# A change to a kernel

A Trainium2 kernel in raw Bass. Each change is traced through the code before it is run; then its result is given, and at the end why.

## The inputs

From the reference program:

~~~python
kernel_name = 'mk_sandwich_d2_jaxref_r8_1e046e'
~~~

The reference program's inputs, by name, type and shape:

~~~text
L0_attn_x: float32 [2, 512, 256]
L0_attn_wq: float32 [256, 256]
L0_attn_wk: float32 [64, 256]
L0_attn_wv: float32 [64, 256]
L0_attn_wo: float32 [256, 256]
L0_ffn_W1: float32 [1024, 256]
L0_ffn_W2: float32 [256, 1024]
L0_ffn_W3: float32 [1024, 256]
L1_attn_Wk: float32 [256, 256]
L1_attn_bk: float32 [256]
L1_attn_Wv: float32 [256, 256]
L1_attn_bv: float32 [256]
L1_attn_Wr: float32 [256, 256]
L1_attn_br: float32 [256]
L1_attn_Wo: float32 [256, 256]
L1_attn_bo: float32 [256]
L1_attn_tmk: float32 [256]
L1_attn_tmv: float32 [256]
L1_attn_tmr: float32 [256]
L1_attn_u: float32 [256]
L1_attn_w: float32 [256]
L1_ffn_gate_w: float32 [256, 32]
L1_ffn_wg: float32 [32, 256, 96]
L1_ffn_wu: float32 [32, 256, 96]
L1_ffn_wd: float32 [32, 96, 256]
L1_ffn_sg: float32 [256, 704]
L1_ffn_su: float32 [256, 704]
L1_ffn_sd: float32 [704, 256]
L1_ffn_seg: float32 [256, 1]
~~~

## The kernel

This version passes the check below. Parts that the changes do not touch are left out, as marked.

~~~python
from contextlib import ExitStack, contextmanager
import numpy as np
import concourse.bass as bass
from concourse import mybir
F32 = mybir.dt.float32
F32R = mybir.dt.float32r
BF16 = mybir.dt.bfloat16
U32 = mybir.dt.uint32
I32 = mybir.dt.int32
ALU = mybir.AluOpType
ACT = mybir.ActivationFunctionType
AX = mybir.AxisListType
P = 128
D = 256
DC = D // P
B, T = 2, 512
N = B * T
TILES = N // P
TPB = T // P
# ... lines 20 to 22 left out
HC = HID // P
E, TOPK, F, SF = 32, 4, 96, 704
MC = -(-(E * F + SF) // P)
# ... lines 26 to 32 stand in the diff
QRING, KP, MAX_AT = 4, 32, 33
TMR, TMK, TMV, UK, WD, BK, BV, BR = range(8)
MIXES = (TMK, TMV, TMR)
# ... lines 36 to 40 left out
        self.eng, self.sem, self.n, self.off = eng, sem, 0, 0
    def step(self, ins):
        ins.then_inc(self.sem, 1)
        self.n += 1
        return ins
    def settle(self):
        self.eng.wait_ge(self.sem, self.off + self.n)
    @contextmanager
    def loop(self, count, per):
        before = self.n
# ... lines 51 to 58 left out
def sandwich_kernel(nc, x, consts, wq, wk, wv, wo, w1, w3, w2, mix_w, vecs, bo, route_w, moe_w,
                    select, out):
    ctx = ExitStack()
    with ctx:
        def sem(name):
            return ctx.enter_context(nc.semaphore(name))
# ... lines 65 to 84 left out
        before = sb("before", [P, P], BF16)
        onesb = sb("onesb", [P, P], BF16)
        pad = sb("pad", [P, XW], F32)
# ... lines 88 to 109 left out
        def place(start, *wanted):
            at[0] = start
            made = [sb(*w) for w in wanted]
            return made, at[0]
        region = at[0]
# ... lines 115 to 118 left out
        (probs, o_cols), end = place(
            stage, ("probs", [P, 2, 10, T], F32), ("o_cols", [P, 2, T], F32))
        (kparts1,), _ = place(end - 2 * T * 4, ("kparts1", [64, 2, T], F32R))
# ... lines 122 to 124 left out
        (xn0, cols0_hi, cols0_lo, w2b, wraw), end = place(
            stage, ("xn0", [P, TPB, D], F32), ("cols0_hi", [P, DC, N], F32R),
            ("cols0_lo", [P, DC, N], F32R), ("w2b", [P, HC, D], F32),
            ("wraw", [P, 4, DC * D], F32))
        assert end <= region_end - 2 * T * 4 - 4096
        (qparts0, kparts0, w2a), _ = place(
            region_end, ("qparts0", [P, 2, DC, T], F32R), ("kparts0", [64, 2, T], F32R),
            ("w2a", [P, HC, D], F32))
        (qparts1,), _ = place(att_at, ("qparts1", [P, 2, DC, T], F32R))
        qparts, kparts = (qparts0, qparts1), (kparts0, kparts1)
        (w1hi, w3hi, w1lo, w3lo), half_q = place(
            region, ("w1hi", [P, DC, HID], F32R), ("w3hi", [P, DC, HID], F32R),
            ("w1lo", [P, DC, HID], F32R), ("w3lo", [P, DC, HID], F32R))
        (w1raw, w3raw), _ = place(half_q - 2 * DC * HID * 4, ("w1raw", [P, DC, HID], F32),
                                  ("w3raw", [P, DC, HID], F32))
        (cols_hi, cols_lo, rows, h_hi, h_lo), end = place(
            half_q, ("cols_hi", [P, DC, N], F32R), ("cols_lo", [P, DC, N], F32R),
            ("rows", [P, TILES, XW], F32), ("h_hi", [P, 2, T], F32R), ("h_lo", [P, 2, T], F32R))
        rw_at = end
        (rwraw, sg, hf), end = place(rw_at, ("rwraw", [P, 4, DC, D], F32),
                                     ("sg", [P, 2, T], F32), ("hf", [P, 2, T], F32))
        rwhi_at = end
        (rwhi, rwlo), end = place(rwhi_at, ("rwhi", [P, 4, DC, D], F32R),
                                  ("rwlo", [P, 4, DC, D], F32R))
        mixing = end
        (xT, mix, mixed), mhi_at = place(
            mixing, ("xT", [P, DC, T + 8], F32), ("mix", [P, DC, T], F32),
            ("mixed", [P, 2, DC, T], F32))
        (m_hi, m_lo, iota), end = place(
            mhi_at, ("m_hi", [P, 3, DC, T], F32R),
            ("m_lo", [P, 3, DC, T], F32R), ("iota", [P, E], F32))
        (gate_hi, gate_lo, bo_sb), end = place(
            end, ("gate_hi", [P, DC, RW], F32R), ("gate_lo", [P, DC, RW], F32R),
            ("bo_sb", [P, D], F32))
        (logits, top8, topi, topf, wtop, wsum, eq, mask), end = place(
            end, ("logits", [P, TILES, RW], F32), ("top8", [P, TILES, 8], F32),
# ... lines 161 to 195 stand in the diff
        (num, den), _ = place(mixing + DC * (T + 8 + T) * 4, ("num", [P, DC, T], F32),
                              ("den", [P, DC, T], F32))
        def chunk(c, part):
            return schunk0[:, 0, part, :] if c == 0 else schunks[:, c - 1, part, :]
        ps = ctx.enter_context(nc.psum_tensor("ps", [P, 8, 512], F32))
        q_dram = nc.dram_tensor("q_parts_scratch", (2, D, N), F32).ap()
        k_dram = nc.dram_tensor("k_parts_scratch", (2, 2 * NKV * HD, N), F32).ap()
        m_dram = nc.dram_tensor("max_parts_scratch", (NG, 2, 4, T), F32).ap()
        x_sorted = nc.dram_tensor("x_sorted_scratch", (BLOCKS * P, XW), F32).ap()
        y_slots = nc.dram_tensor("y_slots_scratch", (N * TOPK, D), F32).ap()
# ... lines 206 to 213 left out
        s_dve = sem("vector_order")
# ... lines 215 to 303 left out
        s_sorted = sem("sorted_rows_padded")
        s_const2 = sem("block_constants_ready")
        mask_ready = sem("routing_mask_ready")
        rank_done = sem("routing_ranks_done")
        w_ready = sem("routing_weights_ready")
        dest_ready = sem("destinations_ready")
        dest_cols = sem("rows_carry_destinations")
# ... lines 311 to 316 stand in the diff
        s_wd = sem("expert_down_loaded")
        s_wgu = sem("expert_up_loaded")
        xb_in = [sem(f"block_rows_loaded_{i}") for i in range(XR)]
        bt_done = sem("block_transposed")
        bt_copied = sem("block_columns_copied")
        bu_done = sem("block_up_done")
        b_silu = sem("block_silu_done")
        b_mul = sem("block_gated")
        bh_done = sem("block_hidden_transposed")
        bh_copied = sem("block_hidden_copied")
        bd_done = sem("block_down_done")
        by_ready = sem("block_rows_out")
        y_out = [sem(f"block_rows_scattered_{i}") for i in range(YR)]
        yc_in = [sem(f"slots_loaded_{i}") for i in range(TILES)]
# ... lines 331 to 366 left out
        SCAN_STEPS = [(0, 0), (1, 0), (0, 1), (0, 2), (0, 3), (1, 1), (0, 4), (1, 2), (1, 3),
                      (1, 4)]
        def z_bank(part, b):
# ... lines 370 to 375 stand in the diff
            for b in range(B):
                sp.dma_start(xa[:, b * TPB:(b + 1) * TPB, :],
                             x_rows[:, b * TPB:(b + 1) * TPB, :]).then_inc(s_x[b], 16)
                if b == 0:
                    sp.dma_start(ident[:], consts[:, 0:P]).then_inc(s_const, 16)
            for n, w in enumerate((wq, wk, wv, wo)):
                cols = w.shape[1]
                sp.dma_start(wraw[:, n, 0:DC * cols],
# ... lines 384 to 399 left out
            def load_k(b, first, last):
                sp.wait_ge(k_spilled, 32 * (b + 1))
                for rg in range(2):
                    for j in range(2):
                        sp.dma_start(
# ... lines 405 to 409 left out
                            .then_inc(k_rest if first else k_in[b], 16)
# ... lines 411 to 470 left out
            sp.dma_start(gate_raw[:, :, :], route_w.rearrange("(k p) o -> p k o", p=P))\
                .then_inc(s_tail, 16)
# ... lines 473 to 482 stand in the diff
                else:
                    sp.wait_ge(w2_lo_done, 2)
# ... lines 485 to 490 left out
            sp.dma_start(
                wd[0:F, :, :],
                moe_w.rearrange("v p f -> (v p) f")[0:E * F, 2 * D:3 * D]
                .rearrange("(e f) d -> f e d", f=F)).then_inc(s_wd, 16)
            def load_up(k):
                for w in range(2):
                    sp.dma_start(
                        wgu[:, k, w, :].rearrange("p (v f) -> p v f", f=P),
                        moe_w[0:FIRST_SHARED, :, w * D + k * P:w * D + (k + 1) * P]
                        .rearrange("v p f -> p v f")).then_inc(s_wgu, 16)
# ... lines 501 to 504 left out
            sp.wait_ge(x_scattered, 16 * TOPK * TILES)
            for i in range(BLOCKS):
# ... lines 507 to 514 stand in the diff
                sp.dma_start(
                    ycomb[:, t, :, :].rearrange("p j d -> p (j d)"),
                    y_slots.rearrange("(t p j) d -> t p (j d)", p=P, j=TOPK)[t])\
# ... lines 518 to 524 left out
        def _(pool):
# ... lines 526 to 529 left out
            def late_constants():
                pool.memset(pad[:, 0:D], 0.0).then_inc(s_pad, 1)
                pool.memset(pad[:, D:D + TOPK], -1.0).then_inc(s_pad, 1)
                pool.memset(pad[:, D + TOPK:XW], NOWHERE).then_inc(s_pad, 1)
                pool.memset(onesb[:, :], 1.0).then_inc(s_const2, 1)
# ... lines 535 to 559 left out
            pool.memset(q_ring[:, :, :, :].bitcast(U32), 0).then_inc(s_ready, 1)
# ... lines 561 to 575 left out
            pool.tensor_tensor(w2lo[:, :, :], w2b[:, :, :], w2hi[:, :, :].bitcast(F32),
                               ALU.subtract).then_inc(butterfly, 1)
# ... lines 578 to 581 left out
            def hide(par, first, last, column, width):
                tiles = probs[:, par, first:last, :].rearrange("p u (b c) -> p (u b) c", c=width)
                tiles = tiles[:, :, column:column + P]
                pool.affine_select(
                    out=tiles, in_=tiles, compare_op=ALU.is_ge, fill=0.0, base=0,
                    pattern=[[0, GQ], [1, P]], channel_multiplier=-1).then_inc(hidden, 1)
            def slot(n, par, pair):
# ... lines 589 to 597 left out
                if has(n, 0):
# ... lines 599 to 604 left out
                    pool.tensor_tensor(m3[:, par, :, 1, :], pairs,
                                       m3[:, par, :, 0, :].bitcast(F32),
                                       ALU.subtract).then_inc(msplit, 1)
# ... lines 608 to 611 left out
                if after in (0, 1):
                    pool.wait_ge(w2_hi_done, 2)
                    c = slice(after * HC // 2, (after + 1) * HC // 2)
                    pool.tensor_tensor(w2lo[:, c, :], w2a[:, c, :], w2hi[:, c, :].bitcast(F32),
                                       ALU.subtract).then_inc(w2_lo_done, 1)
                if after in (3, 4):
                    raw, hi, lo = ((w1raw, w1hi, w1lo), (w3raw, w3hi, w3lo))[after - 3]
                    pool.wait_ge(w13_hi, after - 2)
                    for k in range(DC):
                        pool.tensor_tensor(lo[:, k, :], raw[:, k, :], hi[:, k, :].bitcast(F32),
                                           ALU.subtract).then_inc(w13_lo, 1)
# ... lines 623 to 632 left out
            pool.tensor_tensor(rwlo[:, :, :, :], rwraw[:, :, :, :], rwhi[:, :, :, :].bitcast(F32),
                               ALU.subtract).then_inc(rw_lo, 1)
            pool.wait_ge(s_tail, 48)
            chain.step(pool.tensor_copy(gate_hi[:, :, :], gate_raw[:, :, :]))
            chain.settle()
            pool.tensor_tensor(gate_lo[:, :, :], gate_raw[:, :, :], gate_hi[:, :, :].bitcast(F32),
# ... lines 639 to 647 stand in the diff
                for k in range(DC):
                    pool.wait_ge(mix_hi, (3 * b + q) * DC + k + 1)
                    pool.tensor_tensor(m_lo[:, q, k, :], mixed[:, (3 * b + q) % 2, k, :],
                                       m_hi[:, q, k, :].bitcast(F32), ALU.subtract)\
                        .then_inc(mix_lo, 1)
            def chunk_low(c):
                pool.wait_ge(m_hi_ready, c + 1)
                pool.tensor_tensor(chunk(c, 1), sraw[:, c % 2, :], chunk(c, 0).bitcast(F32),
                                   ALU.subtract).then_inc(m_lo_ready, 1)
            def scatter(u):
                pool.wait_ge(dest_ready, u // TPB + 1)
                pool.wait_ge(dest_cols, u // TPB + 1)
                for j in range(TOPK):
                    pool.indirect_dma_start(
                        out=x_sorted, out_offset=bass.IndirectOffsetOnAxis(
                            ap=dest[:, u, j:j + 1], axis=0),
# ... lines 664 to 668 left out
            power(8)
            chunk_low(0)
            for n in range(9, 12):
# ... lines 672 to 678 stand in the diff
            power(13)
            for u in range(2, TILES):
                scatter(u)
            for i in range(BLOCKS):
                pool.wait_ge(ids_ready, i + 1)
                pool.wait_ge(by_ready, i + 1)
                pool.indirect_dma_start(
                    out=y_slots, out_offset=bass.IndirectOffsetOnAxis(
                        ap=ids[:, i:i + 1], axis=0),
                    in_=yblk[:, i % YR, :], in_offset=None, bounds_check=N * TOPK - 1,
                    oob_is_err=False).then_inc(y_out[i % YR], 16)
# ... lines 690 to 692 left out
        def _(dve):
            chain = Chain(dve, s_dve)
            def rows_of_batch(b):
# ... lines 696 to 702 left out
                for t in range(TPB):
                    u = b * TPB + t
                    dve.tensor_scalar(xn0[:, t, :], xa[:, u, :], rstd[:, u:u + 1], nmr[:, u:u + 1],
                                      ALU.mult, ALU.add).then_inc(ln_rows, 1)
# ... lines 707 to 713 left out
            for b in range(B):
# ... lines 715 to 722 left out
                dve.tensor_scalar(ve[:, h], mv[:, h, 1], LN_EPS, None, ALU.add).then_inc(ln_var, 1)
# ... lines 724 to 726 left out
            for n in range(4):
                cols = DC * (64 if n in (1, 2) else D)
# ... lines 729 to 737 left out
            dve.scalar_tensor_tensor(qsc[:, :], wsc[:, 0:1], float(np.float32(HD) ** -0.5),
                                     wsc[:, 1:2], ALU.mult, ALU.mult).then_inc(s_scale, 1)
# ... lines 740 to 771 left out
            def out_stats(part, b):
# ... lines 773 to 790 left out
                if part == 0:
                    dve.tensor_scalar(ve[:, h], mv[:, h, 1], so2[:, 0:1], LN_EPS,
                                      ALU.mult, ALU.add).then_inc(ln_var, 1)
# ... lines 794 to 796 left out
            def out_apply(part, b):
# ... lines 798 to 808 left out
                for t in range(b * TPB, (b + 1) * TPB):
                    z = (rows[:, t, 0:D] if part == 2 else xa[:, t, :] if part == 3
                         else z_tile(part, b, t - b * TPB))
                    dve.scalar_tensor_tensor(new[:, t, :], z, rstd[:, t:t + 1], old[:, t, :],
                                             ALU.mult, ALU.add).then_inc(z_read, 1)
# ... lines 814 to 822 left out
            def in_apply(part, b):
# ... lines 824 to 829 left out
                for t in range(b * TPB, (b + 1) * TPB):
                    dve.tensor_scalar(rows[:, t, 0:D], new[:, t, :], rstd[:, t:t + 1],
                                      nmr[:, t:t + 1], ALU.mult, ALU.add).then_inc(rows_ready, 1)
            def split_low(turn, b):
                for k in range(DC):
                    dve.wait_ge(cols_h, DC * TURNS[turn, b] + k + 1)
                    dve.tensor_tensor(cols_lo[:, k, b * T:(b + 1) * T],
                                      ps[:, col_bank(turn, b, k), :],
                                      cols_hi[:, k, b * T:(b + 1) * T].bitcast(F32),
                                      ALU.subtract).then_inc(cols_l, 1)
            def slot(n, par, pair):
                for u, (qt, hp, nh) in enumerate(ROWS):
# ... lines 842 to 866 left out
                    if u == DIV_AT and has(n, 4) and n % 2:
# ... lines 868 to 873 left out
                        for two in range(2):
                            at = (g - 1 + two) % 4 * 32
                            dve.tensor_tensor(
# ... lines 877 to 880 left out
                                ALU.mult).then_inc(att_ready, 1)
# ... lines 882 to 894 left out
            def mlp_unit(u):
# ... lines 896 to 905 left out
                dve.tensor_tensor(h_lo[:, par, :], hf[:, par, :], h_hi[:, par, :].bitcast(F32),
                                  ALU.subtract).then_inc(h_lo_done, 1)
# ... lines 908 to 917 left out
            def read_keys(b):
                dve.wait_ge(mix_done, 3 * (b + 1) * DC)
                for m in range(DC):
                    dve.wait_ge(proj_k, 2 * b + m + 1)
                    dve.tensor_scalar(decay[:, m, :], ps[:, 4 + 2 * b + m, :], ubk[:, m:m + 1],
                                      vec[:, WD, m:m + 1], ALU.add, ALU.max).then_inc(k_read, 1)
                    dve.tensor_scalar(gain[:, m, :], ps[:, 4 + 2 * b + m, :], ubw[:, m:m + 1],
                                      0.0, ALU.add, ALU.min).then_inc(k_read, 1)
            def scan(b, m, step):
                if step == 0:
# ... lines 928 to 930 left out
                    dve.scalar_tensor_tensor(num[:, m, :], ps[:, 4 + 2 * b + m, :],
                                             vec[:, BV, m:m + 1], gain[:, m, :], ALU.add,
                                             ALU.mult).then_inc(v_read, 1)
# ... lines 934 to 942 left out
                elif step == 3:
# ... lines 944 to 948 left out
                    dve.scalar_tensor_tensor(den[:, m, :], ps[:, 4 + 2 * b + m, :],
                                             vec[:, BR, m:m + 1], num[:, m, :], ALU.add,
                                             ALU.mult).then_inc(wkv_done, 1)
                else:
                    dve.wait_ge(wkv_hi, 2 * b + m + 1)
                    dve.tensor_tensor(cols_lo[:, m, b * T:(b + 1) * T], den[:, m, :],
                                      cols_hi[:, m, b * T:(b + 1) * T].bitcast(F32),
                                      ALU.subtract).then_inc(wkv_lo, 1)
# ... lines 957 to 997 left out
            def route_top(b):
# ... lines 999 to 1012 left out
                dve.tensor_scalar(wtop[:, h, TOPK], logits[:, h, E], -1.0, None,
                                  ALU.mult).then_inc(route_ex, 1)
# ... lines 1015 to 1025 left out
            def route_weights(b):
                h = slice(b * TPB, (b + 1) * TPB)
                dve.wait_ge(route_exp, b + 1)
                chain.step(dve.tensor_reduce(wsum[:, h, 0], wtop[:, h, 0:TOPK], AX.X, ALU.add))
                chain.step(dve.tensor_scalar(wsum[:, h, 1], wtop[:, h, TOPK], 1.0, None, ALU.add))
                chain.settle()
                chain.step(dve.reciprocal(wsum[:, h, :], wsum[:, h, :]))
                chain.settle()
# ... lines 1034 to 1043 stand in the diff
                chain.step(dve.tensor_copy(blk[:, :], blki[:, :]))
                chain.step(dve.tensor_scalar(before[:, :], hide_cols[:, :], 0.0, None,
# ... lines 1046 to 1051 stand in the diff
                dve.wait_ge(rank_done, b + 1)
# ... lines 1053 to 1064 stand in the diff
                chain.settle()
# ... lines 1066 to 1078 stand in the diff
                    chain.step(dve.tensor_tensor_scan(in1[:, :], onesE[:, :], nb1[:, :],
                                                      in0[:, E - 1:E], ALU.mult, ALU.add))
                    chain.settle()
                    chain.step(dve.tensor_tensor(jump[:, :], in1[:, :], nb1[:, :], ALU.subtract))
                    chain.settle()
                    chain.step(dve.tensor_tensor(jump[:, :], jump[:, :], in0[:, :],
                                                 ALU.subtract))
                    chain.settle()
                    chain.step(dve.tensor_tensor(
                        late[:, :, :], late[:, :, :],
                        jump[:, :].unsqueeze(1).to_broadcast(grid), ALU.mult))
                    chain.settle()
                    chain.step(dve.tensor_tensor(
# ... lines 1092 to 1099 stand in the diff
                    eq[:, :, :, :], eq[:, :, :, :],
                    pos[:, :, :].unsqueeze(2).to_broadcast(shape), ALU.mult))
                chain.settle()
                chain.step(dve.tensor_reduce(destf[:, :, :], eq[:, :, :, :], AX.X, ALU.add))
                chain.settle()
                dve.tensor_copy(rows[:, h, D:D + TOPK], destf[:, :, :]).then_inc(dest_cols, 1)
                dve.tensor_copy(dest[:, h, :], destf[:, :, :]).then_inc(dest_ready, 1)
            def block_experts():
                chain.step(dve.tensor_scalar(blkA[:, :], in0[:, :], blk[:, 0:1], None, ALU.is_le))
                chain.settle()
                chain.step(dve.tensor_reduce(blkB[:, 0:1], blkA[:, :], AX.X, ALU.add))
                chain.settle()
                chain.step(dve.tensor_scalar(blkA[:, :], in1[:, :], blk[:, 0:1], None, ALU.is_le))
                chain.step(dve.tensor_scalar(blkB[:, 1:2], blkB[:, 0:1], float(E), -float(E),
                                             ALU.is_ge, ALU.mult))
                chain.settle()
                chain.step(dve.tensor_reduce(blkB[:, 2:3], blkA[:, :], AX.X, ALU.add))
                chain.step(dve.tensor_tensor(blkB[:, 0:1], blkB[:, 0:1], blkB[:, 1:2], ALU.add))
                chain.settle()
                chain.step(dve.tensor_tensor(blkB[:, 0:1], blkB[:, 0:1], blkB[:, 2:3], ALU.add))
                chain.settle()
# ... lines 1121 to 1127 stand in the diff
                for k in range(DC):
                    dve.wait_ge(mix_hi, (3 * b + q) * DC + k + 1)
                    dve.tensor_tensor(m_lo[:, q, k, :], mixed[:, (3 * b + q) % 2, k, :],
                                      m_hi[:, q, k, :].bitcast(F32), ALU.subtract)\
# ... lines 1132 to 1169 left out
            def block_in(i):
# ... lines 1171 to 1173 left out
                dve.tensor_copy(xcol[:, i % 2, :], ps[:, i % 2, 0:D]).then_inc(bt_copied, 1)
# ... lines 1175 to 1178 left out
            def block_ids(i):
                chain.settle()
                dve.tensor_reduce(ids[:, i:i + 1], xblk[:, i % XR, D:D + TOPK + 1], AX.X, ALU.max)\
                    .then_inc(ids_ready, 1)
            def block_gate(i):
                dve.wait_ge(b_silu, i + 1)
                if i >= 2:
                    dve.wait_ge(bh_done, i - 1)
                dve.tensor_tensor(hb[:, i % 2, :], gb[:, i % 2, :], ps[:, 2 + i % 2, F:2 * F],
                                  ALU.mult).then_inc(b_mul, 1)
            def block_hidden(i):
                dve.wait_ge(bh_done, i + 1)
                if i >= 2:
# ... lines 1192 to 1206 stand in the diff
                for j in range(TOPK):
                    chain.settle()
                    for t in tiles:
                        if j == 0:
                            dve.wait_ge(yc_in[t], 16)
                        ins = dve.scalar_tensor_tensor(
                            xa[:, t, :], ycomb[:, t, j, :], wtop[:, t, j:j + 1],
                            xa[:, t, :], ALU.mult, ALU.add)
                        if j < TOPK - 1:
# ... lines 1216 to 1231 left out
        def _(act):
            def ones_rows(b, rg):
                act.copy(k_all[64 * rg + KP:64 * rg + 64, b * NKV * T:(b + 1) * NKV * T]
                         .rearrange("r (n c) -> r n c", c=P),
                         ones[64 * rg + KP:64 * rg + 64, :].unsqueeze(1)
                         .to_broadcast((64 - KP, NKV * T // P, P))).then_inc(k_ones, 1)
# ... lines 1238 to 1240 left out
            def first_high(b):
                cs = slice(b * T, (b + 1) * T)
                for k in range(DC):
                    act.wait_ge(tr_done, 2 * b + k + 1)
                    act.copy(cols0_hi[:, k, cs], ps[:, 2 * b + k, :]).then_inc(hi_done, 1)
            first_high(0)
            act.wait_ge(s_w, 64)
            for n in range(4):
                cols = DC * (64 if n in (1, 2) else D)
# ... lines 1250 to 1252 left out
            for b in range(B):
# ... lines 1254 to 1256 left out
                act.copy(kparts[b][:, 0, :], ps[0:64, 2 * b, :]).then_inc(k_scaled, 1)
# ... lines 1258 to 1270 left out
            act.copy(w2hi[:, :, :], w2b[:, :, :]).then_inc(butterfly, 1)
# ... lines 1272 to 1276 left out
            def shift(part, b):
# ... lines 1278 to 1280 left out
                for t in range(b * TPB, (b + 1) * TPB):
                    if part == 3:
                        act.wait_ge(z_read, 3 * TILES + t + 1)
# ... lines 1284 to 1286 left out
            def slot(n, par, pair):
                for u in range(2 * CU):
# ... lines 1289 to 1295 left out
                    if u == OC_AT and has(n, 3) and (n - 3) % 2:
# ... lines 1297 to 1301 left out
                        act.copy(o_cols[:, 0, :], ps[:, 7, :]).then_inc(o_copied, 1)
                if n == 1:
# ... lines 1304 to 1308 left out
                    act.copy(w2hi[:, :, :], w2a[:, :, :]).then_inc(w2_hi_done, 1)
                if n in (1, 2):
                    ones_rows(1, n - 1)
                if n in (NG - 2, NG - 1):
                    raw, hi = ((w1raw, w1hi), (w3raw, w3hi))[n - NG + 2]
                    act.wait_ge(s_post[n - NG + 2], 16 * DC)
                    act.copy(hi[:, :, :], raw[:, :, :]).then_inc(w13_hi, 1)
# ... lines 1316 to 1324 left out
            def high(u, par):
                act.wait_ge(mul_done, u + 1)
                need(act, down_done, u - 1)
                act.copy(h_hi[:, par, :], hf[:, par, :]).then_inc(h_hi_done, 1)
            def columns(b):
                act.wait_ge(xt_zero, b + 1)
                for k in range(DC):
                    act.wait_ge(cols_full, DC * ALL_TURNS[2, b] + k + 1)
                    act.copy(xT[:, k, 1:T + 1], ps[:, col_bank(2, b, k), :]).then_inc(xt_ready, 1)
            def mixes(b, q):
                act.wait_ge(xt_ready, 2 * b + 2)
                at = (3 * b + q) % 2
                first = (3 * b + q) * DC
# ... lines 1338 to 1342 left out
                for k in range(DC):
                    act.wait_ge(mix_done, first + k + 1)
# ... lines 1345 to 1348 left out
                    act.copy(m_hi[:, q, k, :], mixed[:, at, k, :]).then_inc(mix_hi, 1)
            def copy_logits(b):
# ... lines 1351 to 1353 left out
                act.copy(logits_t[:, :], ps[0:RW, 4 + 2 * b, :]).then_inc(logit_copied, 1)
# ... lines 1355 to 1360 left out
            def wkv_high(b, m):
                act.wait_ge(wkv_done, 2 * b + m + 1)
                act.copy(cols_hi[:, m, b * T:(b + 1) * T], den[:, m, :]).then_inc(wkv_hi, 1)
            def chunk_high(c):
# ... lines 1365 to 1369 left out
                act.copy(chunk(c, 0), sraw[:, c % 2, :]).then_inc(m_hi_ready, 1)
# ... lines 1371 to 1442 left out
            def block_silu(i):
                act.wait_ge(bu_done, i + 1)
                if i >= 2:
                    act.wait_ge(b_mul, i - 1)
                act.activation(gb[:, i % 2, :], ps[:, 2 + i % 2, 0:F], ACT.Silu)\
                    .then_inc(b_silu, 1)
            def block_out(i):
                act.wait_ge(bd_done, i + 1)
                if i >= YR:
                    act.wait_ge(y_out[i % YR], 16 * (i // YR))
                act.copy(yblk[:, i % YR, :], ps[:, 4 + i % 2, 0:D]).then_inc(by_ready, 1)
            def diagonal(b, i):
                for j in range(TOPK):
# ... lines 1456 to 1468 stand in the diff
        def _(pe):
            pe.wait_ge(s_const, 16)
            def first_transposes(b):
# ... lines 1472 to 1519 left out
            def score_rows(g, u):
# ... lines 1521 to 1523 left out
                for h in range(nh):
                    end = h * w + w
# ... lines 1526 to 1530 left out
                    for rg in range(2):
                        own, masks = ((identb, hide_cols), (swapped, hide_swap))[rg]
                        pe.matmul(ps[:, u % 2 * 2 + rg, end - P:end], own[lane(rg, 64), :],
                                  masks[lane(rg, 64), :], start=False, stop=False)
                    for rg in range(2):
                        own, masks = ((swapped, hide_swap), (identb, hide_cols))[rg]
# ... lines 1537 to 1711 left out
            def ranks(b):
                pe.wait_ge(s_ids, 1)
                pe.wait_ge(mask_ready, b + 1)
                row = ps[:, 5 + 2 * b, 144:144 + TPB * E]
                own = mask[:, b * TPB:(b + 1) * TPB, :].rearrange("p t e -> p (t e)")
# ... lines 1717 to 1742 left out
            def shared_down(s):
                u, b, c = B * HC + s, s // SHARED, s % SHARED
                f = slice(2 * D, 3 * D)
# ... lines 1746 to 1750 left out
                    .then_inc(down_done, 1)
            def block_row():
                pe.wait_ge(blk_ready, 1)
# ... lines 1754 to 1763 stand in the diff
                    mm = pe.transpose(ps[:, i % 2, k * P:(k + 1) * P],
# ... lines 1765 to 1792 stand in the diff
            for u in range(1, B * HC):
                if u == HC:
                    pe.wait_ge(cols_l, DC * TURNS[1, 1] + DC)
# ... lines 1796 to 1848 left out
            pe.wait_ge(etab_ready, 1)
            pe.wait_ge(s_wd, 16)
            pe.wait_ge(s_wgu, 64)
            pe.wait_ge(zs_done, TILES)
            experts = {}
# ... lines 1854 to 1864 stand in the diff
                for i in range(2):
                    pe.wait_ge(diag_ready, 2 * b + i + 1)
                    pe.wait_ge(yc_in[b * TPB + 2 + i], 16)
                    for j in range(TOPK):
                        mm = pe.matmul(ps[:, 2 * b + i, 0:D], diag[:, b, i, j, :],
                                       ycomb[:, b * TPB + 2 + i, j, :],
                                       start=j == 0, stop=j == TOPK - 1)
                    mm.then_inc(yc_mm, 1)
def kernel(**inputs):
# ... lines 1874 to 1888 left out
    place = _np.arange(P)
# ... lines 1890 to 1894 left out
        _np.eye(P), hide, had, _np.tile(_np.arange(E), (P, 1))], axis=1)
# ... lines 1896 to 1932 left out
~~~

## The check

Each version is built for the chip and then run in the instruction-level simulator with its race detector on. The run must end, and the outputs must be finite and agree with the reference within bounds. A version can fail by a data race, a semaphore race, a deadlock, NaN or inf, wrong values, a read of memory that it has not written, or a refusal by the build. The simulator fills memory that was never written with NaN and refuses most reads of bytes that still belong to an earlier tile.

## Change 1, to the kernel above

~~~diff
--- before.py
+++ after.py
@@ -26,7 +26,11 @@
 RW = 34
 FIRST_SHARED = E * F // P
 SHARED = MC - FIRST_SHARED
-BLOCKS = N * TOPK // P + E - 1
+HB = P // 2
+LIMITS = N // HB - 1
+FREE = N * TOPK // HB
+BLOCKS = (E + FREE) // 2
+TRIOS = BLOCKS // 3
 XW = D + 12
 XR, YR = 4, 4
 NOWHERE = float(1 << 20)
@@ -161,35 +165,39 @@
             ("topi", [P, TILES, 8], U32), ("topf", [P, TILES, 8], F32),
             ("wtop", [P, TILES, TOPK + 1], F32), ("wsum", [P, TILES, 2], F32),
             ("eq", [P, TPB, TOPK, E], F32), ("mask", [P, TILES, E], BF16))
-        (nb0, nb1, in0, in1, ex0, jump, lim0, onesE, pos, late, destf, dest), end = place(
+        (nb0, nb1, in0, in1, ex0, jump, lim0, own, onesE, pos, late, destf, dest), end = place(
             end, ("nb0", [P, E], F32), ("nb1", [P, E], F32),
             ("in0", [P, E], F32), ("in1", [P, E], F32), ("ex0", [P, E], F32),
-            ("jump", [P, E], F32), ("lim0", [P, E], F32), ("onesE", [P, E], F32),
+            ("jump", [P, E], F32), ("lim0", [P, E], F32), ("own", [P, E], F32), ("onesE", [P, E], F32),
             ("pos", [P, TPB, E], F32), ("late", [P, TPB, E], F32),
             ("destf", [P, TPB, TOPK], F32), ("dest", [P, TILES, TOPK], U32))
         (idn, placi, placf, thri, thr, blki, blk, blkA, blkB, etab, ids), end = place(
-            end, ("idn", [P, TILES, TOPK], I32), ("placi", [P, BLOCKS + 1], I32),
-            ("placf", [P, BLOCKS + 1], F32),
-            ("thri", [P, 8], I32), ("thr", [P, 8], F32), ("blki", [P, 1], I32),
+            end, ("idn", [P, TILES, TOPK], I32), ("placi", [P, 2 * BLOCKS], I32),
+            ("placf", [P, BLOCKS], F32),
+            ("thri", [P, LIMITS], I32), ("thr", [P, LIMITS], F32), ("blki", [P, 1], I32),
             ("blk", [P, 1], F32), ("blkA", [P, E], F32), ("blkB", [P, 4], F32),
-            ("etab", [1, 64], U32), ("ids", [P, BLOCKS + 1], U32))
+            ("etab", [1, FREE], U32), ("ids", [P, BLOCKS], U32))
         (gate_raw,), end = place(end, ("gate_raw", [P, DC, RW], F32))
         (sraw,), _ = place(end, ("sraw", [P, 2, 3 * D], F32))
         (wd,), _ = place(wsg_at, ("wd", [P, E, D], F32))
-        (schunk0, over, hb), end = place(
-            rw_at, ("schunk0", [P, 1, 2, 3 * D], F32R), ("over", [P, E, 8], F32),
-            ("hb", [P, 2, F], F32))
+        (schunk0, over), end = place(
+            rw_at, ("schunk0", [P, 1, 2, 3 * D], F32R), ("over", [P, E, LIMITS], F32))
         assert end <= rw_at + 4 * DC * D * 4
         (schunks, logits_t), end = place(
             region, ("schunks", [P, SHARED - 1, 2, 3 * D], F32R), ("logits_t", [RW, T], F32))
         assert end <= half_q
         wgu_at = mhi_at - 2 * E * F * 4
+        (wcopy, wdcopy), end = place(
+            region, ("wcopy", [P, 2, DC, 2, F], F32), ("wdcopy", [P, 2, D], F32))
+        assert end <= half_q
         (wgu,), _ = place(wgu_at, ("wgu", [P, DC, 2, E * F], F32))
         (xblk, xcol, hcol, gb), end = place(
             rwhi_at, ("xblk", [P, XR, XW], F32), ("xcol", [P, 2, D], F32),
             ("hcol", [P, 2, P], F32), ("gb", [P, 2, F], F32))
         assert end <= wgu_at
-        (yblk,), _ = place(rw_at + 4 * DC * D * 4, ("yblk", [P, YR, D], F32))
+        (yblk, hb), end = place(rw_at + 4 * DC * D * 4, ("yblk", [P, YR, D], F32),
+                                ("hb", [P, 2, F], F32))
+        assert end <= rwhi_at
         (ycomb,), _ = place(wgu_at, ("ycomb", [P, TILES, TOPK, D], F32))
         (diag,), _ = place(half_q, ("diag", [P, B, 2, TOPK, P], F32))
         (decay, gain), _ = place(mixing, ("decay", [P, DC, T], F32), ("gain", [P, DC, T], F32))
@@ -311,6 +319,7 @@
         blk_ready = sem("block_experts_ready")
         blk_row = sem("block_experts_as_row")
         etab_ready = sem("block_table_ready")
+        w_copied = sem("second_half_weights_copied")
         x_scattered = sem("rows_scattered")
         ids_ready = sem("block_ids_ready")
         m_loaded = [sem(f"shared_chunk_loaded_{i}") for i in range(2)]
@@ -370,6 +379,13 @@
             return 2 if part == 0 and b == 0 else 4 if part == 3 else 4 + 2 * b
         def z_tile(part, b, t):
             return ps[:, z_bank(part, b) + t // 2, (t % 2) * D:(t % 2 + 1) * D]
+        def half(n):
+            return slice(HB * n, HB * (n + 1))
+        def own_expert(i):
+            return None if i % 3 == 2 else i // 3 * 2 + i % 3
+        def first_rows(i):
+            own = own_expert(i)
+            return E * HB + i * HB, (E + BLOCKS + i // 3) * HB if own is None else own * HB
         block = ctx.enter_context(nc.Block())
         @block.sync
         def _(sp):
@@ -473,10 +489,10 @@
             sp.dma_start(iota[:, :], consts[:, 3 * P:3 * P + E]).then_inc(s_tail, 16)
             sp.dma_start(bo_sb[:, :], bo.to_broadcast((P, D))).then_inc(s_tail, 16)
             sp.wait_ge(s_pad, 3)
-            for n in range(7):
+            for n in range(6):
                 sp.dma_start(
-                    x_sorted[n * 9 * P:(n + 1) * 9 * P, :].rearrange("(b p) f -> p b f", p=P),
-                    pad[:, :].unsqueeze(1).to_broadcast((P, 9, XW))).then_inc(s_sorted, 16)
+                    x_sorted[n * 8 * P:(n + 1) * 8 * P, :].rearrange("(b p) f -> p b f", p=P),
+                    pad[:, :].unsqueeze(1).to_broadcast((P, 8, XW))).then_inc(s_sorted, 16)
             def load_chunk(c):
                 if c >= 2:
                     sp.wait_ge(m_lo_ready, c - 1)
@@ -507,8 +523,9 @@
                 if i >= XR:
                     sp.wait_ge(bt_done, i - XR + 1)
                     sp.wait_ge(ids_ready, i - XR + 1)
-                sp.dma_start(xblk[:, i % XR, :], x_sorted[i * P:(i + 1) * P, :])\
-                    .then_inc(xb_in[i % XR], 16)
+                for n, first in enumerate(first_rows(i)):
+                    sp.dma_start(xblk[half(n), i % XR, :], x_sorted[first:first + HB, :])\
+                        .then_inc(xb_in[i % XR], 16)
             for r in range(YR):
                 sp.wait_ge(y_out[r], 16 * len(range(r, BLOCKS, YR)))
             for t in range(TILES):
@@ -639,9 +656,13 @@
                                ALU.subtract).then_inc(gate_split, 1)
             pool.iota(idn[:, :, :], [[P * TOPK, TILES], [1, TOPK]], base=0,
                       channel_multiplier=TOPK).then_inc(s_const2, 1)
-            pool.iota(placi[:, :], [[P, BLOCKS + 1]], base=0, channel_multiplier=1)\
+            pool.iota(placi[:, 0:BLOCKS], [[HB, BLOCKS]], base=0, channel_multiplier=1)\
                 .then_inc(s_const2, 1)
-            pool.iota(thri[:, :], [[P, 8]], base=0, channel_multiplier=0).then_inc(s_const2, 1)
+            pool.iota(placi[:, BLOCKS:2 * BLOCKS].rearrange("p (g m) -> p g m", m=3),
+                      [[2 * HB, TRIOS], [HB, 3]], base=0, channel_multiplier=1)\
+                .then_inc(s_const2, 1)
+            pool.iota(thri[:, :], [[HB, LIMITS]], base=HB, channel_multiplier=0)\
+                .then_inc(s_const2, 1)
             pool.iota(blki[:, :], [[0, 1]], base=0, channel_multiplier=1).then_inc(s_const2, 1)
             pool.memset(onesE[:, :], 1.0).then_inc(s_const2, 1)
             def mix_low(b, q):
@@ -672,7 +693,7 @@
                 power(n)
             for c in range(1, SHARED):
                 chunk_low(c)
-            pool.wait_ge(s_sorted, 7 * 16)
+            pool.wait_ge(s_sorted, 6 * 16)
             scatter(0)
             scatter(1)
             power(12)
@@ -1034,10 +1055,18 @@
                 dve.tensor_tensor(
                     wtop[:, h, 0:TOPK], wtop[:, h, 0:TOPK],
                     wsum[:, h, 0:1].to_broadcast((P, TPB, TOPK)), ALU.mult).then_inc(w_ready, 1)
+            def free_places(row):
+                return row.rearrange("p (g m) -> p g m", m=3)[:, :, 2]
             def block_constants():
-                dve.wait_ge(s_const2, 6)
+                dve.wait_ge(s_const2, 7)
                 chain.step(dve.memset(rows[:, :, D + TOPK:XW], 0.0))
-                chain.step(dve.tensor_copy(placf[:, :], placi[:, :]))
+                chain.step(dve.tensor_scalar(placf[half(0), :], placi[half(0), 0:BLOCKS],
+                                             float(E * HB), None, ALU.add))
+                chain.step(dve.tensor_scalar(placf[half(1), :], placi[half(1), BLOCKS:],
+                                             float(-HB), None, ALU.add))
+                chain.step(dve.tensor_scalar(
+                    free_places(placf[half(1), :]), placi[half(1), 0:TRIOS],
+                    float((E + BLOCKS - 1) * HB), None, ALU.add))
                 chain.settle()
                 chain.step(dve.tensor_copy(rows[:, :, D + TOPK + 1:D + 2 * TOPK + 1], idn[:, :, :]))
                 chain.step(dve.tensor_copy(thr[:, :], thri[:, :]))
@@ -1046,6 +1075,10 @@
                                              ALU.is_lt))
                 chain.settle()
                 dve.memset(blkB[:, :], 0.0).then_inc(s_ids, 1)
+            def to_own(rank):
+                chain.step(dve.scalar_tensor_tensor(
+                    pos[:, :, :], rank, float(HB),
+                    own[:, :].unsqueeze(1).to_broadcast((P, TPB, E)), ALU.is_lt, ALU.mult))
             def route_places(b):
                 h = slice(b * TPB, (b + 1) * TPB)
                 grid = (P, TPB, E)
@@ -1053,12 +1086,13 @@
                 rank = ps[:, 5 + 2 * b, 144:144 + TPB * E].rearrange("p (t e) -> p t e", e=E)
                 total = ps[:, 5 + 2 * b, 272:272 + E]
                 chain.step(dve.tensor_tensor(
-                    over[:, :, :], total.unsqueeze(2).to_broadcast((P, E, 8)),
-                    thr[:, :].unsqueeze(1).to_broadcast((P, E, 8)), ALU.is_gt))
+                    over[:, :, :], total.unsqueeze(2).to_broadcast((P, E, LIMITS)),
+                    thr[:, :].unsqueeze(1).to_broadcast((P, E, LIMITS)), ALU.is_gt))
                 if b == 1:
                     chain.step(dve.tensor_tensor(
                         late[:, :, :], rank, lim0[:, :].unsqueeze(1).to_broadcast(grid),
                         ALU.is_ge))
+                    to_own(rank)
                 chain.settle()
                 nb = (nb0, nb1)[b]
                 chain.step(dve.tensor_reduce(nb[:, :], over[:, :, :], AX.X, ALU.add))
@@ -1066,13 +1100,19 @@
                 if b == 0:
                     chain.step(dve.tensor_tensor_scan(in0[:, :], onesE[:, :], nb0[:, :], 0.0,
                                                       ALU.mult, ALU.add))
-                    chain.step(dve.tensor_scalar(lim0[:, :], nb0[:, :], float(P), None, ALU.mult))
-                    chain.settle()
-                    chain.step(dve.tensor_tensor(ex0[:, :], in0[:, :], nb0[:, :], ALU.subtract))
+                    chain.step(dve.tensor_scalar(lim0[:, :], nb0[:, :], float(HB), float(HB),
+                                                 ALU.mult, ALU.add))
                     chain.settle()
                     chain.step(dve.scalar_tensor_tensor(
-                        pos[:, :, :], ex0[:, :].unsqueeze(1).to_broadcast(grid), float(P), rank,
-                        ALU.mult, ALU.add))
+                        ex0[:, :], in0[:, :], float(E - 1), nb0[:, :], ALU.add, ALU.subtract))
+                    chain.settle()
+                    chain.step(dve.tensor_tensor(own[:, :], iota[:, :], ex0[:, :], ALU.subtract))
+                    chain.settle()
+                    to_own(rank)
+                    chain.settle()
+                    chain.step(dve.tensor_tensor(
+                        late[:, :, :], pos[:, :, :], ex0[:, :].unsqueeze(1).to_broadcast(grid),
+                        ALU.add))
                 else:
                     chain.step(dve.tensor_tensor(nb1[:, :], nb1[:, :], nb0[:, :], ALU.subtract))
                     chain.settle()
@@ -1092,8 +1132,11 @@
                         late[:, :, :], late[:, :, :],
                         ex0[:, :].unsqueeze(1).to_broadcast(grid), ALU.add))
                     chain.settle()
-                    chain.step(dve.scalar_tensor_tensor(
-                        pos[:, :, :], late[:, :, :], float(P), rank, ALU.mult, ALU.add))
+                    chain.step(dve.tensor_tensor(late[:, :, :], late[:, :, :], pos[:, :, :],
+                                                 ALU.add))
+                chain.settle()
+                chain.step(dve.scalar_tensor_tensor(
+                    pos[:, :, :], late[:, :, :], float(HB), rank, ALU.mult, ALU.add))
                 chain.settle()
                 shape = (P, TPB, TOPK, E)
                 chain.step(dve.tensor_tensor(
@@ -1121,7 +1164,7 @@
                 dve.tensor_scalar(blkB[:, 3:4], blkB[:, 0:1], float(E - 1), None, ALU.min)\
                     .then_inc(blk_ready, 1)
                 dve.wait_ge(blk_row, 1)
-                dve.tensor_copy(etab[:, :], ps[0:1, 7, 0:64]).then_inc(etab_ready, 1)
+                dve.tensor_copy(etab[:, :], ps[0:1, 7, 0:FREE]).then_inc(etab_ready, 1)
             def shared_unit(s):
                 mlp_unit(B * HC + s)
             def mix_low(b, q):
@@ -1192,15 +1235,15 @@
                     dve.wait_ge(bd_done, i - 1)
                 dve.tensor_copy(hcol[0:F, i % 2, :], ps[0:F, 6 + i % 2, 0:P])\
                     .then_inc(bh_copied, 1)
-            for i in range(BLOCKS + 2):
+            for i in range(BLOCKS + 3):
                 if i < BLOCKS:
                     block_in(i)
-                if 0 <= i - 1 < BLOCKS:
-                    block_gate(i - 1)
+                if 0 <= i - 3 < BLOCKS:
+                    block_hidden(i - 3)
+                if 0 <= i - 2 < BLOCKS:
+                    block_gate(i - 2)
                 if i < BLOCKS:
                     block_ids(i)
-                if 0 <= i - 2 < BLOCKS:
-                    block_hidden(i - 2)
             def combine(b):
                 dve.wait_ge(zs_done, (b + 1) * TPB)
                 tiles = [b * TPB, b * TPB + 1]
@@ -1456,13 +1499,25 @@
                     ins = act.mul(diag[:, b, i, j, :], ident[:, :],
                                   wtop[:, b * TPB + 2 + i, j:j + 1])
                 ins.then_inc(diag_ready, 1)
-            for i in range(BLOCKS + 2):
-                if i % 8 == 0 and 8 <= i <= 32:
+            def copy_weights(c, e):
+                act.copy(wcopy[:, c % 2, :, :, :], wgu[:, :, :, bass.ds(e * F, F)])
+                act.copy(wdcopy[0:F, c % 2, :],
+                         wd[0:F, bass.ds(e, 1), :].rearrange("p o d -> p (o d)"))\
+                    .then_inc(w_copied, 1)
+            act.wait_ge(etab_ready, 1)
+            act.wait_ge(s_wd, 16)
+            act.wait_ge(s_wgu, 64)
+            for i in range(BLOCKS + 3):
+                if i % 8 == 1 and 8 <= i <= 33:
                     diagonal(*divmod(i // 8 - 1, 2))
-                if i < BLOCKS:
-                    block_silu(i)
-                if i >= 2:
-                    block_out(i - 2)
+                c = i // 3
+                if i % 3 == 0 and c < TRIOS - 1:
+                    copy_weights(c, act.value_load(etab[0:1, BLOCKS + c:BLOCKS + c + 1],
+                                                   min_val=0, max_val=E - 1))
+                if 0 <= i - 1 < BLOCKS:
+                    block_silu(i - 1)
+                if 0 <= i - 3 < BLOCKS:
+                    block_out(i - 3)
             shift(3, 0)
             shift(3, 1)
         @block.tensor
@@ -1754,10 +1809,8 @@
                 pe.matmul(ps[0:1, 7, 0:P], blkB[:, 3:4], ident[:, :], start=True, stop=True)\
                     .then_inc(blk_row, 1)
             def block_in(i):
-                pe.wait_ge(xb_in[i % XR], 16 * (i // XR + 1))
-                if i >= 2:
-                    pe.wait_ge(bt_copied, i - 1)
-                else:
+                pe.wait_ge(xb_in[i % XR], 32 * (i // XR + 1))
+                if i == 0:
                     pe.wait_ge(silu_done, B * (HC + SHARED))
                     pe.wait_ge(mul_done, B * (HC + SHARED))
                 for k in range(DC):
@@ -1765,28 +1818,44 @@
                                       xblk[:, i % XR, k * P:(k + 1) * P], ident[:, :])
                 mm.then_inc(bt_done, 1)
             def block_up(i, e):
+                own, c = own_expert(i), i // 3
                 pe.wait_ge(bt_copied, i + 1)
-                if i >= 2:
-                    pe.wait_ge(b_mul, i - 1)
+                if own is None and c < TRIOS - 1:
+                    pe.wait_ge(w_copied, c + 1)
                 for k in range(DC):
-                    mm = pe.matmul(
-                        ps[:, 2 + i % 2, 0:2 * F].rearrange("p (w f) -> p w f", w=2),
-                        xcol[:, i % 2, k * P:(k + 1) * P], wgu[:, k, :, bass.ds(e * F, F)],
-                        start=k == 0, stop=k == DC - 1)
+                    cols = xcol[:, i % 2, k * P:(k + 1) * P]
+                    up = ps[:, 2 + i % 2, 0:2 * F].rearrange("p (w f) -> p w f", w=2)
+                    free = wgu[:, k, :, bass.ds(e * F, F)]
+                    if i == BLOCKS - 1:
+                        mm = pe.matmul(up, cols, free, start=k == 0, stop=k == DC - 1)
+                    else:
+                        second = (wcopy[:, c % 2, k, :, :] if own is None
+                                  else wgu[:, k, :, own * F:(own + 1) * F])
+                        pe.matmul(up[half(0)], cols[:, half(0)], free, start=k == 0,
+                                  stop=k == DC - 1)
+                        mm = pe.matmul(up[half(1)], cols[:, half(1)], second, start=k == 0,
+                                       stop=k == DC - 1)
                 mm.then_inc(bu_done, 1)
             def block_hidden(i):
                 pe.wait_ge(b_mul, i + 1)
-                if i >= 2:
-                    pe.wait_ge(bh_copied, i - 1)
                 pe.transpose(ps[0:F, 6 + i % 2, 0:P], hb[:, i % 2, :], ident[:, :])\
                     .then_inc(bh_done, 1)
             def block_down(i, e):
+                own, c = own_expert(i), i // 3
                 pe.wait_ge(bh_copied, i + 1)
                 if i >= 2:
                     pe.wait_ge(by_ready, i - 1)
-                pe.matmul(ps[:, 4 + i % 2, 0:D], hcol[0:F, i % 2, :],
-                          wd[0:F, bass.ds(e, 1), :].rearrange("p o d -> p (o d)"),
-                          start=True, stop=True).then_inc(bd_done, 1)
+                free = wd[0:F, bass.ds(e, 1), :].rearrange("p o d -> p (o d)")
+                if i == BLOCKS - 1:
+                    mm = pe.matmul(ps[:, 4 + i % 2, 0:D], hcol[0:F, i % 2, :], free,
+                                   start=True, stop=True)
+                else:
+                    pe.matmul(ps[half(0), 4 + i % 2, 0:D], hcol[0:F, i % 2, half(0)], free,
+                              start=True, stop=True)
+                    mm = pe.matmul(ps[half(1), 4 + i % 2, 0:D], hcol[0:F, i % 2, half(1)],
+                                   wdcopy[0:F, c % 2, :] if own is None else wd[0:F, own, :],
+                                   start=True, stop=True)
+                mm.then_inc(bd_done, 1)
             mlp_up(0)
             out_product(1)
             pe.wait_ge(w2_lo_done, 2)
@@ -1854,11 +1923,15 @@
             for i in range(BLOCKS + 3):
                 if i < BLOCKS:
                     block_in(i)
+                    if i % 4 == 0:
+                        _, loaded = nc.values_load_multi_w_load_instructions(
+                            etab[0:1, i:i + 4], engines=[mybir.EngineType.PE], min_val=0,
+                            max_val=E - 1)
+                        experts.update(enumerate(loaded, i))
+                if 0 <= i - 3 < BLOCKS:
+                    block_hidden(i - 3)
                 if 0 <= i - 1 < BLOCKS:
-                    experts[i - 1] = pe.value_load(etab[0:1, i - 1:i], min_val=0, max_val=E - 1)
                     block_up(i - 1, experts[i - 1])
-                if 0 <= i - 2 < BLOCKS:
-                    block_hidden(i - 2)
                 if 0 <= i - 3 < BLOCKS:
                     block_down(i - 3, experts.pop(i - 3))
             for b in range(B):
~~~

### Trace

1. Diff inventory.
 - Constants: HB=64, LIMITS=15, FREE=64, BLOCKS=(32+64)//2=48 (was 63), TRIOS=16.
 - Tiles: `own` is new; `placi` [P,96], `placf` [P,48], `thri`/`thr` [P,15]; `over` [P,E,15]; `hb` now follows `yblk`; `wcopy`/`wdcopy` sit at `region`.
 - New `w_copied`, `half`, `own_expert`, `first_rows`.
 - SP: six pad DMAs, two half-block loads per block on `xb_in`.
 - Pool: iotas, and the `s_sorted` wait.
 - DVE: `block_constants`, `to_own`, `route_places`, etab width, loop order.
 - ACT: `copy_weights`, later silu/out.
 - PE: split up/down matmuls, four-wide register loads, three waits removed.

2. Space.
 - `schunk0` 6144 + `over` 32·15·4=1920 gives 8064 ≤ 8192.
 - `yblk` 4096 + `hb` 768 fits below `rwhi_at` (8192 bytes of `sg`/`hf`).
 - `wcopy` 3072 + `wdcopy` 2048 = 5120, inside `schunks` (5·2·768·4=30720).
 - The tail grows by under 200 bytes net; its limit is not printed.

3. Does padding cover x_sorted? 6·8·128=6144=48·128 rows, and Pool waits 6·16. Free halves used: each expert needs at most (t−1)/64 beyond its own when t>0. At most 63 of the 64 are used, so free half 63 (block 47, second half) stays padding. The full-width matmul there with block 47's first expert is harmless, and `c < TRIOS - 1` skips only that copy.

4. Places. Own rows 64e+rank; free rows (31+ex)·64+rank. Batch 0: `ex0` = in0+31−nb0, `own` = iota−ex0, `late` = iota if rank<64, else ex0; ×64+rank is right. Batch 1: `lim0` = 64·nb0+64, and a late row gets jump+ex0 = in1ex+31−nb0, the right offset. Rank<64 can never be late. Each dependent read has a `chain.settle()` before it.

5. `placf`. First half: 64i+p+2048. Second half: 128g+64m+p−64, matching own expert 2g+m; for m=2, 64g+p+(32+48−1)·64, matching `first_rows`. `s_const2` totals onesb, idn, two placi, thri, blki, onesE: 7, as waited.

6. The order of those writes. `placf[half(1), :]` is written over all 48 columns; the next step writes `free_places(placf[half(1), :])`, columns 2, 5, …, 47 of the same partitions. `chain.settle()` comes only after both, so sixteen columns per partition have two writers with no wait between. Does anything else order them? Only the DVE queue. The Trainium skill's vector engine page speaks of a drain between ops, but says it is no data-visibility fence and that an op which is not held starts earlier; here both outputs start at partition 64. It does not state that such a pair of writes is safe without a semaphore. The same function contains a contrast: `dve.memset(rows[:, :, D + TOPK:XW], 0.0)`, then `chain.settle()`, then the `idn` copy into part of those columns. In the old text that settle had no reader to serve; it separates two overlapping writes. The new pair lacks this and remains open.

7. `xb_in`: each use adds 32, and PE waits 32·(i//4+1). Reuse waits `bt_done` and `ids_ready`, so pairs in one slot do not mix.

8. Removed PE waits.
 - `block_in(i)` drops `bt_copied` i−1, but `block_up(i-2)`, one trip earlier, waited for exactly i−1.
 - `block_up(i)` drops `b_mul` i−1, but in its trip i+1, `block_hidden(i-2)` comes first and waits i−1.
 - `block_hidden(i)` drops `bh_copied`, but `block_down(i-1)` waited for i.
 - For i=1, the silu/mul waits of i=0 still hold.
 - `xcol`'s wait lines are left out, yet transpose i completes after up i−2, since matmuls complete in program order on PE.

9. Deadlock, trip i. PE hidden(i−3) needs DVE gate(i−3), trip i−1. PE up(i−1) needs DVE block_in(i−1), trip i−1. PE down(i−3) needs DVE hidden(i−3), trip i, which needs PE's hidden, already issued. ACT silu(i−1) needs PE up(i−1); when i−1=3c+2, its copy ran at ACT trip 3c. Trips 0 to 2 have no guarded stages before their time; trips 48 to 50 only drain. No cycle.

10. `wcopy` reuse. Copy c at trip 3c overwrites block 3c−4's weights; out(3c−4) in trip 3c−1 waited `bd_done` 3c−3, which closes it. The first write lands on schunk 1, last used by shared down 7; ACT's `need(act, down_done, u - 1)` at the last shared unit covers it, with the ACT order before the loop partly left out. One increment covers two ACT copies, the completion-order idiom `diagonal` already uses. `ycomb` overwrites `wgu` only after every `y_out`, past the copies.

11. `hb` over `hf`: DVE's `h_lo` subtraction needs ACT's `h_hi`, copied from `hf`, so the last ACT read precedes the gate write. Its wait line is left out.

12. PE halves: output partitions 0 and 64 are legal column tiles, and a start clears only the written quadrants, by the Trainium skill's PSUM page. Thus half 1's start leaves half 0's sum intact. Shapes: [128,64] against [128,2,96], [96,64] against [96,256]. Registers: loads at i=0,4,…,44 cover 0..47; ACT reads etab 48..62.

13. Weighing. Arithmetic, pipeline and PSUM close. The one open place is step 6: two overlapping DVE writes to `placf` with no settle, on every schedule. A detector that asks for a semaphore between same-engine writes, as the settled `rows` pair suggests, reports it first. If queue order suffices there, the version should pass. The forecast leans to a data race on `placf`.

Verdict before the run: it fails with a data race (chance of passing: 46 in 100).

### Result

The version failed with a data race.

~~~text
RaceCondition: Single-core race (core 0)
WRITE(placf_151) without proper synchronization with prior op WRITE(placf_151) which is DVE instruction #406, but this WRITE is only synchronized with DVE instructions through #399.
Prior Instruction I-2197 : DVE TensorScalarPtr out=[dt.float32@placf_151_set+3072:[[48, 64], [1, 48]]] in=[dt.int32@placi_150_set+6192:[[96, 64], [1, 48]], -64] op0=AluOpType.add reverse0=False op1=AluOpType.bypass reverse1=False apply_transpose=False is_tensor_scalar_addr=False is_scalar_tensor_tensor=False is_tensor_tensor_scan=False negate_second_output=False  update:S[vector_order]++1
Current Instruction I-2198 : DVE TensorScalarPtr out=[dt.float32@placf_151_set+3074:[[48, 64], [3, 16]]] in=[dt.int32@placi_150_set+6144:[[96, 64], [1, 16]], 5056] op0=AluOpType.add reverse0=False op1=AluOpType.bypass reverse1=False apply_transpose=False is_tensor_scalar_addr=False is_scalar_tensor_tensor=False is_tensor_tensor_scan=False negate_second_output=False  update:S[vector_order]++1
~~~

## Trying a fix

Step 6 found it: I-2197 is the `float(-HB)` write of all 48 columns of `placf[half(1), :]`, I-2198 the `free_places` write of 16 of them. The latter is synchronized only through #399, while its overlapping predecessor is #406; a `chain.settle()` must separate them.

~~~diff
--- before.py
+++ after.py
@@ -1065,4 +1065,5 @@
                 chain.step(dve.tensor_scalar(placf[half(1), :], placi[half(1), BLOCKS:],
                                              float(-HB), None, ALU.add))
+                chain.settle()
                 chain.step(dve.tensor_scalar(
                     free_places(placf[half(1), :]), placi[half(1), 0:TRIOS],
~~~

The added wait covers both earlier `placf` steps, so the `free_places` write comes after the write it overlaps. The wait counts only DVE steps already issued, so it cannot deadlock, and no count or space changes. The printed writes of `pos`, `late`, `ex0` and `own` are already settled. What remains is a later fault that this one hid: the `wcopy` bytes over the shared chunks, `hb` over `hf`, or the removed PE waits, partly resting on lines left out. Chance of passing: 80 in 100.

The patched version passed the check.

The run confirms that one `chain.settle()` between the two `placf` steps removes the race, and the check reported no second fault; nothing was run on a chip. The patch puts the two overlapping writes in order and keeps the whole change. It gives up the overlap of the `free_places` step with the `half(1)` write before it. Moving that step below the `chain.settle()` already there would need no extra wait.

## Why change 1 failed

For this check, overlapping DVE writes need a semaphore wait or an explicit drain between them, and queue order does not count: the message shows this for the two `placf` writes. Before the change a single `tensor_copy` wrote `placf`, so no element had two writers and no wait was needed.

Whether a chip would be harmed is unclear and not run. The Trainium skill's vector engine page measures stale same-engine reads after writes and says the drain is no visibility fence; those measurements are of reads, not of two writes in a row.

The trace in hindsight. The forecast was right, and step 6 decided it. Its inference from the settled `rows` memset and `idn` copy matched the detector's rule, which settles the doubt left in step 13 about whether queue order suffices for the checker; it settles nothing about the chip. The patched version keeps the other changes, so it passes in the simulator with the arithmetic, the pipeline and the removed waits that steps 3 to 12 argue for; the pass does not prove each argument alone. Step 11 and parts of steps 8 and 10 rested on left-out wait lines.

To carry over. When a change fills a whole row and then overwrites some of its columns, both on the Vector engine, look for a semaphore wait or an explicit drain between the two writes, or make their elements disjoint; this detector does not accept DVE queue order for overlapping writes.
